# A change to a kernel

A Trainium2 kernel in raw Bass for eight cores. Each change is traced through the code before it is run; then its result is given, and at the end why.

## The inputs

The reference program's inputs, by name, type and shape, before any split over the cores:

~~~text
dense_ctx: float32 [512, 16]
ids: int32 [512, 39]
tbl_0: float32 [125000, 16]
tbl_1: float32 [1000, 16]
tbl_2: float32 [125000, 16]
tbl_3: float32 [125000, 16]
tbl_4: float32 [125000, 16]
tbl_5: float32 [125000, 16]
tbl_6: float32 [1250, 16]
tbl_7: float32 [1250, 16]
tbl_8: float32 [12500, 16]
tbl_9: float32 [1250, 16]
tbl_10: float32 [1000, 16]
tbl_11: float32 [12500, 16]
tbl_12: float32 [125000, 16]
tbl_13: float32 [125000, 16]
tbl_14: float32 [1000, 16]
tbl_15: float32 [1250, 16]
tbl_16: float32 [12500, 16]
tbl_17: float32 [1000, 16]
tbl_18: float32 [125000, 16]
tbl_19: float32 [12500, 16]
tbl_20: float32 [125000, 16]
tbl_21: float32 [125000, 16]
tbl_22: float32 [125000, 16]
tbl_23: float32 [125000, 16]
tbl_24: float32 [1000, 16]
tbl_25: float32 [125000, 16]
tbl_26: float32 [1000, 16]
tbl_27: float32 [12500, 16]
tbl_28: float32 [125000, 16]
tbl_29: float32 [12500, 16]
tbl_30: float32 [1250, 16]
tbl_31: float32 [1250, 16]
tbl_32: float32 [1000, 16]
tbl_33: float32 [1250, 16]
tbl_34: float32 [1250, 16]
tbl_35: float32 [12500, 16]
tbl_36: float32 [1250, 16]
tbl_37: float32 [12500, 16]
tbl_38: float32 [1250, 16]
W_top1: float32 [400, 512]
b_top1: float32 [512]
W_top2: float32 [512, 256]
b_top2: float32 [256]
W_top3: float32 [256, 1]
L0_rec_W0: float32 [128, 1521]
L0_rec_b0: float32 [128]
L0_rec_W1: float32 [128, 4992]
L0_rec_b1: float32 [128]
L0_rec_W2: float32 [128, 4992]
L0_rec_b2: float32 [128]
~~~

## The kernel

This version passes the check below.

~~~python
from contextlib import ExitStack
import numpy as np
import concourse.bass as bass
from concourse import mybir
ALU = mybir.AluOpType
ACT = mybir.ActivationFunctionType
AX_X = mybir.AxisListType.X
F32 = mybir.dt.float32
F32R = mybir.dt.float32r
I32 = mybir.dt.int32
CORES = 8
P = 128
BANK = 512
BATCH, F, D = 512, 39, 16
H = 128
B = BATCH // CORES
TILE_B = P // D
TILES = B // TILE_B
SINGLES = 2
GATHERS = 3
GATHER_F = F // GATHERS
ROWS = TILE_B * GATHER_F
NGATHER = TILES * GATHERS
SPREAD_GROUPS = [(2, 5), (5, TILES)]
def spread_group_of(t):
    return [a <= t < b for a, b in SPREAD_GROUPS].index(True)
NDELTA = (F + 1) // 2
PAIRS = NDELTA * F
CHUNK_DELTAS = P // F
PAIR_ROWS = CHUNK_DELTAS * F
PAIR_CHUNKS = -(-NDELTA // CHUNK_DELTAS)
PAD_PAIRS = PAIR_CHUNKS * PAIR_ROWS
QUAD_PARTS = [[(0, 2), (2, 4), (4, PAIR_CHUNKS)], [(0, 4), (4, PAIR_CHUNKS)]]
WRAPPED = F + NDELTA - 1
WRAPPED_ROWS = F + PAIR_CHUNKS * CHUNK_DELTAS - 1
WRAPPED_F = WRAPPED_ROWS - F - GATHER_F
JC = BANK // H
CHUNKS = -(-F // JC)
FIELDS = [list(range(c * JC, min(F, c * JC + JC))) for c in range(CHUNKS)]
VBANKS = 5
V_AT, SIDE_AT, QUAD_AT = [2, 3, 0, 1, 6], 4, [7, 5]
LAST_G2_AT, STRIPS = 2, 4
STRIP_B = TILE_B // STRIPS
STRIP = P // STRIPS
ACT_CHUNKS = [[1, 3, 5, 7, 9]] + [[2, 5, 8]] * 2 + [[1, 4, 6, 8]] * 4 + [[0, 2, 4]]
DVE_CHUNKS = [[c for c in range(CHUNKS) if c not in a] for a in ACT_CHUNKS]
NPROD = max(len(a) for a in ACT_CHUNKS)
G2_FIRST = 12
G2_FIELDS = [(0, G2_FIRST), (G2_FIRST, F + 1)]
FE = F + 1
K_TOP = 3
N1, N2 = 512, 256
M1, M2 = N1 // P, N2 // P
WIDE = 96
QUARTER = 32
QUARTERS = P // QUARTER
HALF_B = QUARTER
HALF_T = HALF_B // TILE_B
COL_B0, COL_B2, COL_BT1 = 0, 1, 2
COL_BT2 = COL_BT1 + M1
COL_WT3 = COL_BT2 + M2
NCOLS = COL_WT3 + M2
CONST_IDENT, CONST_TILE = 0, P
CONST_BSEL = CONST_TILE + TILE_B
CONST_JSEL = CONST_BSEL + TILE_B
CONST_FOLD = CONST_JSEL + GATHER_F
NCONST = CONST_FOLD + HALF_B
X0_AT = (PAIR_CHUNKS - QUAD_PARTS[1][0][1]) * P
SIDE_X1, SIDE_G2 = 0, P
SPREAD_EMB_AT = 0
PAIR_PRODUCTS_AT = 3
TURN_AT = 4
TURN_OUT_AT = 5
FORM_AT = {(0, 1): 1, (1, 0): 2, (2, 0): 3, (2, 7): 4, (3, 5): 5, (4, 3): 6, (5, 3): 7}
FIRST_AT = {(1, 1): 2, (2, 1): 3, (2, 8): 4, (3, 6): 5, (4, 4): 6, (5, 4): 7}
PRODUCTS_AT = {(1, 2): 2, (2, 2): 3, (2, 9): 4, (3, 8): 5, (4, 6): 6, (5, 6): 7}
G2_AT = {(2, 1): 0, (3, 1): 1, (4, 1): 2, (4, 9): 3, (5, 9): 4, (6, 9): 5, (7, 7): 6}
Z1_AT = 5
W2_AT = {6: (0, 2), 7: (4, 6, 8)}
LAYER0_FROM = [6, 5, 5] + [2] * (TILES - 3)
LAYER0_PARTS = [range(0, 3), range(3, 5), range(5, 7)]
SPREAD_IN = {3: 0, 6: 1}
Z3_TILE, Z3_AT = 6, 4
W1_AHEAD = [2] * 4 + [4] * (CHUNKS - 4)
LO_FIRST = 4
B1_AT = 4
WARM = [16, 4, 1, 0]
GATHER_STEPS = [9, 13, 17, 21, NGATHER]
def parts_done(t, n):
    return sum(len(QUAD_PARTS[u]) for u in range(t)) + n
def x0_done(t):
    return 2 * min(t, SINGLES) + max(t - SINGLES, 0) + 1
def dve_chunk(t, c):
    return c in DVE_CHUNKS[t]
def sums_done(t, c):
    before = sum(len(FIELDS[x]) for u in range(t) for x in DVE_CHUNKS[u])
    return before + sum(len(FIELDS[x]) for x in DVE_CHUNKS[t] if x <= c)
def muls_done(t, k):
    before = sum(len(FIELDS[x]) for u in range(t) for x in ACT_CHUNKS[u])
    return before + sum(len(FIELDS[x]) for x in ACT_CHUNKS[t][:k + 1])
def partials_done(t, i):
    return sum(len(ACT_CHUNKS[u]) + 1 for u in range(t)) + i
def build_program():
    return bass.Bass("TRN2", target_bir_lowering=False)
def bass_dlrm(nc, table, index, consts, cols, w0, b1, w1, w2, dense, wt1_h, wt1_d, wt2_h, y):
    ctx = ExitStack()
    with ctx:
        def sb(name, shape, dt=F32):
            return ctx.enter_context(nc.sbuf_tensor(name, shape, dt))
        def sem(name):
            return ctx.enter_context(nc.semaphore(name))
        index_raw = sb("index_raw", [ROWS, 2, NGATHER], I32)
        row_of = sb("row_of", [ROWS, NGATHER], I32)
        const_sb = sb("const_sb", [P, NCONST])
        col_sb = sb("col_sb", [P, NCOLS])
        ident = const_sb[:, CONST_IDENT:CONST_IDENT + P]
        tile_mask = const_sb[:, CONST_TILE:CONST_TILE + TILE_B]
        sample_mask = const_sb[0:ROWS, CONST_BSEL:CONST_BSEL + TILE_B]
        parts_fold = const_sb[:, CONST_FOLD:CONST_FOLD + HALF_B]
        field_select = const_sb[0:ROWS, CONST_JSEL:CONST_JSEL + GATHER_F]
        b1_row = sb("b1_row", [P, H])
        emb = sb("emb", [ROWS, NGATHER, D])
        emb_spread = sb("emb_spread", [ROWS, SINGLES, GATHERS, TILE_B, D])
        x0 = sb("x0", [P, TILES, WRAPPED])
        spread = sb("spread", [P, TILES, TILE_B, FE])
        quad_t = sb("quad_t", [P, 2, PAD_PAIRS])
        quad = sb("quad", [PAIR_ROWS, 2, PAIR_CHUNKS * P])
        w0_raw = sb("w0_raw", [PAIR_ROWS, 2, PAIR_CHUNKS * H])
        x0_rows = nc.dram_tensor("x0_rows", (TILES - SINGLES, WRAPPED_ROWS, P), F32, kind="Internal").ap()
        pair_second = w0_raw
        choose = sb("choose", [F, CHUNK_DELTAS, F])
        w0_sum = sb("w0_sum", [PAIR_ROWS, PAIR_CHUNKS * H])
        w_raw = sb("w_raw", [P, F * H])
        w1_hi = sb("w1_hi", [P, F * H], F32R)
        w1_lo = sb("w1_lo", [P, F * H], F32R)
        w2_sb = sb("w2_sb", [P, F * H])
        x1_hi = sb("x1_hi", [P, TILES, P], F32R)
        x1_lo = sb("x1_lo", [P, TILES, P], F32R)
        acc = sb("acc", [P, 2, 2 * H])
        prod = sb("prod", [P, 2, NPROD, JC * H])
        partial = sb("partial", [P, 2, JC * H])
        x2 = sb("x2", [P, 2, H])
        g2_flat = sb("g2_flat", [P, F * B + WIDE])
        g2_sb = g2_flat[:, 0:FE * B].rearrange("p (j b) -> p j b", b=B)
        z2 = g2_flat[:, F * B:F * B + WIDE]
        b0_x16 = sb("b0_x16", [P, 1])
        b2_x16 = sb("b2_x16", [P, 1])
        z1_raw = sb("z1_raw", [P, B])
        z1 = sb("z1", [P, WIDE])
        z3_parts = sb("z3_parts", [P, 2, H])
        z3 = sb("z3", [P, WIDE])
        dense_sb = sb("dense_sb", [D, WIDE])
        wt1 = sb("wt1", [P, K_TOP, N1])
        wt1_dense = sb("wt1_dense", [D, N1])
        wt2 = sb("wt2", [P, M1, N2])
        h1 = sb("h1", [P, M1, WIDE])
        h2 = sb("h2", [P, M2, WIDE])
        y_row = sb("y_row", [1, B])
        ps = ctx.enter_context(nc.psum_tensor("ps", [P, 8, BANK], F32))
        side = ps[:, SIDE_AT, :]
        quad_ps = [ps[:, at, :] for at in QUAD_AT]
        def v(g):
            return ps[:, V_AT[g % VBANKS], :]
        x0_ps = quad_ps[1][:, X0_AT:X0_AT + F]
        def quad_part_ps(t, a, b):
            half = QUAD_PARTS[1][0][1]
            if t == 0 and a < QUAD_PARTS[0][0][1]:
                return v(1)[0:PAIR_ROWS, a * P:b * P]
            if a < half:
                return quad_ps[0][0:PAIR_ROWS, a * P:b * P]
            return quad_ps[1][0:PAIR_ROWS, (a - half) * P:(b - half) * P]
        idle_ps = v(0)[:, 0:P]
        pair_first = quad_ps[1][0:PAIR_ROWS, 0:P]
        x1_ps = [side[:, SIDE_X1:SIDE_X1 + P] if t < SINGLES else quad_ps[0][:, 0:P] for t in range(TILES)]
        g2_ps = side[:, SIDE_G2:SIDE_G2 + TILE_B * FE]
        g2_last_ps = ps[:, LAST_G2_AT:LAST_G2_AT + STRIPS, 0:STRIP_B * FE]
        h1_ps = [(quad_ps[0] if c < M1 // 2 else v(2))[:, (c % 2) * WIDE:(c % 2 + 1) * WIDE] for c in range(M1)]
        z3_parts_ps = [quad_ps[1][:, 0:H], v(3)[:, 0:H]]
        z3_ps = [quad_ps[1][:, H:H + HALF_B], v(3)[:, H:H + HALF_B]]
        h2_ps = [v(4)[:, 0:WIDE], side[:, 0:WIDE]]
        y_ps = quad_ps[1][0:1, 0:WIDE]
        s_index, s_const, s_cols, s_b1, s_w0 = (sem(n) for n in ("s_index", "s_const", "s_cols", "s_b1", "s_w0"))
        s_w1 = [sem(f"s_w1_{c}") for c in range(CHUNKS)]
        s_w2 = sem("s_w2")
        s_top, s_out = sem("s_top"), sem("s_out")
        s_field = [[sem(f"s_field{t}_{n}") for n in range(GATHERS)] for t in range(SINGLES)]
        s_gathered = [sem(f"s_gathered{t}") for t in range(SINGLES, TILES)]
        s_x0_rows = [sem(f"s_x0_rows{t}") for t in range(SINGLES, TILES)]
        s_pairs = [sem(f"s_pairs{t}") for t in range(SINGLES, TILES)]
        s_row_of = sem("s_row_of")
        s_ready = sem("s_ready")
        s_zeros = sem("s_zeros")
        s_w0_sum = sem("s_w0_sum")
        s_w1_hi, s_w1_lo = sem("s_w1_hi"), sem("s_w1_lo")
        s_scaled = sem("s_scaled")
        s_emb_spread = sem("s_emb_spread")
        s_x0_ps = sem("s_x0_ps")
        s_x0 = sem("s_x0")
        s_spread = sem("s_spread")
        s_spread_group = sem("s_spread_group")
        s_quad_t = sem("s_quad_t")
        s_quad_ps = sem("s_quad_ps")
        s_quad = sem("s_quad")
        s_quad_rows = sem("s_quad_rows")
        s_first = sem("s_first")
        s_choose = sem("s_choose")
        s_x1_ps = sem("s_x1_ps")
        s_x1_hi, s_x1_lo = sem("s_x1_hi"), sem("s_x1_lo")
        s_z1 = sem("s_z1")
        s_v = sem("s_v")
        s_sum = sem("s_sum")
        s_mul = sem("s_mul")
        s_partial = sem("s_partial")
        s_x2 = sem("s_x2")
        s_g2_ps = sem("s_g2_ps")
        s_g2 = sem("s_g2")
        s_g2_last = sem("s_g2_last")
        s_z1_full = sem("s_z1_full")
        s_z3_parts_ps, s_z3_parts = sem("s_z3_parts_ps"), sem("s_z3_parts")
        s_z3_ps, s_z3 = sem("s_z3_ps"), sem("s_z3")
        s_h1_ps, s_h2_ps, s_y_ps = sem("s_h1_ps"), sem("s_h2_ps"), sem("s_y_ps")
        s_h1_act, s_h1_dve, s_h2_act, s_h2_dve = (sem(n) for n in ("s_h1_act", "s_h1_dve", "s_h2_act", "s_h2_dve"))
        s_y = sem("s_y")
        def chunk_cols(c):
            return slice(FIELDS[c][0] * H, (FIELDS[c][-1] + 1) * H)
        block = ctx.enter_context(nc.Block())
        @block.sync
        def _(sp):
            sp.dma_start(index_raw[:, :, :], index).then_inc(s_index, 16)
            sp.dma_start(const_sb[:, :], consts).then_inc(s_const, 16)
            sp.dma_start(w0_raw[:, :, :], w0).then_inc(s_w0, 16)
            sp.dma_start(col_sb[:, :], cols).then_inc(s_cols, 16)
            for c in range(CHUNKS):
                if c >= W1_AHEAD[c]:
                    sp.wait_ge(s_w1[c - W1_AHEAD[c]], 16)
                if c == B1_AT:
                    sp.dma_start(b1_row[:, :], b1.broadcast_to([P, H])).then_inc(s_b1, 16)
                sp.dma_start(w_raw[:, chunk_cols(c)], w1[:, chunk_cols(c)]).then_inc(s_w1[c], 16)
            def lay_w2(c):
                a, b = FIELDS[c][0] * H, (FIELDS[c + 1][-1] + 1) * H
                sp.dma_start(w2_sb[:, a:b], w2[:, a:b]).then_inc(s_w2, 16)
            def lay_rows(t):
                g = t * GATHERS
                sp.wait_ge(s_gathered[t - SINGLES], 16 * GATHERS)
                sp.dma_start(x0_rows[t - SINGLES, 0:F, :].rearrange("(g f) (b d) -> (f b) g d", g=GATHERS, d=D),
                             emb[:, g:g + GATHERS, :]).then_inc(s_x0_rows[t - SINGLES], 16)
                for at, one, n in ((F, g, GATHER_F), (F + GATHER_F, g + 1, WRAPPED_F)):
                    sp.dma_start(x0_rows[t - SINGLES, at:at + n, :].rearrange("f (b d) -> (f b) d", d=D),
                                 emb[0:n * TILE_B, one, :]).then_inc(s_x0_rows[t - SINGLES], 16)
            def lay_pairs(t):
                rows = x0_rows[t - SINGLES, :, :]
                sp.wait_ge(s_x0_rows[t - SINGLES], 48)
                if t - 2 >= SINGLES:
                    sp.wait_ge(s_quad_rows, t - 1 - SINGLES)
                else:
                    sp.wait_ge(s_w0_sum, 1)
                for e in range(CHUNK_DELTAS):
                    second = bass.AP(tensor=rows.tensor, offset=rows.offset + e * P,
                                     ap=[[P, F], [CHUNK_DELTAS * P, PAIR_CHUNKS], [1, P]])
                    sp.dma_start(pair_second[e * F:(e + 1) * F, t % 2, :].rearrange("j (c p) -> j c p", p=P),
                                 second).then_inc(s_pairs[t - SINGLES], 16)
            for t in range(SINGLES, TILES):
                lay_rows(t)
                lay_pairs(t)
                for c in W2_AT.get(t, ()):
                    lay_w2(c)
            sp.wait_ge(s_zeros, 1)
            sp.dma_start(dense_sb[:, 0:B], dense).then_inc(s_top, 16)
            sp.dma_start(wt1_dense[:, :], wt1_d).then_inc(s_top, 16)
            sp.dma_start(wt1[:, :, :], wt1_h).then_inc(s_top, 16)
            sp.dma_start(wt2[:, :, :], wt2_h).then_inc(s_top, 16)
            sp.wait_ge(s_y, 1)
            sp.dma_start(y, y_row[:, :]).then_inc(s_out, 16)
            sp.wait_ge(s_out, 16)
        @block.gpsimd
        def _(pool):
            def gather(g):
                t, n = divmod(g, GATHERS)
                nc.gpsimd.indirect_dma_start(
                    emb[:, g, :], None, table, bass.IndirectOffsetOnAxis(row_of[:, g:g + 1], 0)).then_inc(
                        s_field[t][n] if t < SINGLES else s_gathered[t - SINGLES], 16)
            def spread_x0(t):
                pool.wait_ge(s_x0, x0_done(t))
                pool.wait_ge(s_ready, 1)
                nc.gpsimd.tensor_tensor(
                    spread[:, t, :, 0:F], tile_mask.unsqueeze(2).broadcast_to([P, TILE_B, F]),
                    x0[:, t, 0:F].unsqueeze(1).broadcast_to([P, TILE_B, F]), ALU.mult).then_inc(s_spread, 1)
            def sum_products(t, gathers):
                into, last = partial[:, t % 2, :], len(ACT_CHUNKS[t]) - 1
                gathers = list(gathers)
                for k in range(1, last + 1):
                    w = len(FIELDS[ACT_CHUNKS[t][k]]) * H
                    if k > 1:
                        pool.wait_ge(s_partial, partials_done(t, k - 1))
                    elif t >= 2:
                        pool.wait_ge(s_x2, t - 1)
                    pool.wait_ge(s_mul, muls_done(t, k))
                    nc.gpsimd.tensor_tensor(into[:, 0:w], prod[:, t % 2, 0, 0:w] if k == 1 else into[:, 0:w],
                                            prod[:, t % 2, k, 0:w], ALU.add).then_inc(s_partial, 1)
                    if gathers:
                        gather(gathers.pop(0))
                pool.wait_ge(s_partial, partials_done(t, last))
                nc.gpsimd.tensor_tensor(into[:, 0:2 * H], into[:, 0:2 * H], into[:, 2 * H:4 * H],
                                        ALU.add).then_inc(s_partial, 1)
                for g in gathers:
                    gather(g)
            def finish_x2(t):
                into = partial[:, t % 2, :]
                pool.wait_ge(s_partial, partials_done(t, len(ACT_CHUNKS[t])))
                if t < TILES - 1:
                    pool.wait_ge(s_sum, sums_done(t, CHUNKS))
                    nc.gpsimd.tensor_tensor(into[:, 0:2 * H], into[:, 0:2 * H], acc[:, t % 2, :],
                                            ALU.add).then_inc(s_partial, 1)
                    pool.wait_ge(s_partial, partials_done(t + 1, 0))
                if t >= 2:
                    pool.wait_ge(s_g2_ps, t - 1)
                nc.gpsimd.tensor_tensor(x2[:, t % 2, :], into[:, 0:H], into[:, H:2 * H], ALU.add).then_inc(s_x2, 1)
            for one in (z1, z2, z3, dense_sb):
                nc.gpsimd.memset(one[:, B:WIDE], 0.0)
            for several in (h1, h2):
                ins = nc.gpsimd.memset(several[:, :, B:WIDE], 0.0)
            ins.then_inc(s_zeros, 1)
            pool.wait_ge(s_index, 16)
            nc.gpsimd.tensor_tensor(row_of[:, :], index_raw[:, 0, :], index_raw[:, 1, :], ALU.add).then_inc(s_row_of, 1)
            pool.wait_ge(s_row_of, 1)
            for g in range(GATHER_STEPS[0]):
                if g == SINGLES * GATHERS:
                    pool.wait_ge(s_x1_ps, 1)
                gather(g)
            pool.wait_ge(s_const, 16)
            for t in range(TILES):
                if t < SINGLES:
                    spread_x0(t)
                sum_products(t, range(GATHER_STEPS[t], GATHER_STEPS[t + 1]) if t < len(GATHER_STEPS) - 1 else ())
                finish_x2(t)
        @block.scalar
        def _(act):
            def w1_high(c):
                act.wait_ge(s_w1[c], 16)
                nc.scalar.activation(w1_hi[:, chunk_cols(c)], w_raw[:, chunk_cols(c)], ACT.Copy).then_inc(s_w1_hi, 1)
            def copy_x0(t):
                act.wait_ge(s_x0_ps, t + 1)
                nc.scalar.activation(x0[:, t, 0:F], x0_ps, ACT.Copy).then_inc(s_x0, 1)
                if t < SINGLES:
                    nc.scalar.activation(x0[:, t, F:WRAPPED], x0_ps[:, 0:WRAPPED - F], ACT.Copy).then_inc(s_x0, 1)
            def spread_part(group, n):
                a, b = SPREAD_GROUPS[group]
                if n == 0:
                    act.wait_ge(s_ready, 1)
                    act.wait_ge(s_x0, x0_done(b - 1))
                nc.scalar.activation(spread[:, a:b, n, 0:F], x0[:, a:b, 0:F], ACT.Copy,
                                     scale=tile_mask[:, n:n + 1]).then_inc(s_spread_group, 1)
            def copy_quad(t):
                for part, (a, b) in enumerate(QUAD_PARTS[t]):
                    act.wait_ge(s_quad_ps, parts_done(t, part + 1))
                    nc.scalar.activation(quad[:, t % 2, a * P:b * P], quad_part_ps(t, a, b), ACT.Copy).then_inc(s_quad, 1)
            def x1_high(t):
                if t == 0:
                    act.wait_ge(s_cols, 16)
                act.wait_ge(s_x1_ps, t + 1)
                nc.scalar.activation(x1_hi[:, t, :], x1_ps[t], ACT.Identity,
                                     bias=col_sb[:, COL_B0:COL_B0 + 1]).then_inc(s_x1_hi, 1)
            def products(t, c):
                k = ACT_CHUNKS[t].index(c)
                act.wait_ge(s_v, t * CHUNKS + c + 1)
                if t >= 2 and k == 0:
                    act.wait_ge(s_x2, t - 1)
                for x, j in enumerate(FIELDS[c]):
                    nc.scalar.activation(prod[:, t % 2, k, x * H:(x + 1) * H],
                                         v(t * CHUNKS + c)[:, x * H:(x + 1) * H],
                                         ACT.Copy, scale=x0[:, t, j:j + 1]).then_inc(s_mul, 1)
            def g2_out(t):
                act.wait_ge(s_g2_ps, t + 1)
                nc.scalar.activation(g2_sb[:, :, t * TILE_B:(t + 1) * TILE_B],
                                     g2_ps.rearrange("p (b j) -> p j b", b=TILE_B), ACT.Copy).then_inc(s_g2, 1)
            def z3_out(half):
                act.wait_ge(s_z3_parts_ps, half + 1)
                nc.scalar.activation(z3_parts[:, half, :], z3_parts_ps[half], ACT.Copy).then_inc(s_z3_parts, 1)
            def z3_full(half):
                act.wait_ge(s_z3_ps, half + 1)
                nc.scalar.activation(z3[:, half * HALF_B:(half + 1) * HALF_B], z3_ps[half], ACT.Identity,
                                     bias=b2_x16[:, 0:1]).then_inc(s_z3, 1)
            act.wait_ge(s_const, 16)
            nc.scalar.activation(choose[:, :, :], ident[0:F, 0:F].unsqueeze(1).broadcast_to([F, CHUNK_DELTAS, F]),
                                 ACT.Copy).then_inc(s_choose, 1)
            for c in range(2):
                w1_high(c)
            copy_x0(0)
            w1_high(2)
            copy_quad(0)
            w1_high(3)
            x1_high(0)
            nc.scalar.mul(b0_x16[:, :], col_sb[:, COL_B0:COL_B0 + 1], float(D)).then_inc(s_scaled, 1)
            nc.scalar.mul(b2_x16[:, :], col_sb[:, COL_B2:COL_B2 + 1], float(D)).then_inc(s_scaled, 1)
            for t in range(TILES):
                for c in range(CHUNKS):
                    if t == 0 and c + LO_FIRST < CHUNKS:
                        w1_high(c + LO_FIRST)
                    if c == TURN_OUT_AT and t + 1 < SINGLES:
                        copy_quad(t + 1)
                    if t in SPREAD_IN and c < TILE_B:
                        spread_part(SPREAD_IN[t], c)
                    if (t, c - 1) in FORM_AT:
                        copy_x0(FORM_AT[t, c - 1])
                    if c == LAYER0_FROM[t] + len(LAYER0_PARTS) and t + 1 < TILES:
                        x1_high(t + 1)
                    if not dve_chunk(t, c):
                        products(t, c)
                    if (t, c) in G2_AT:
                        g2_out(G2_AT[t, c])
                    if (t, c) == (Z3_TILE, 7):
                        z3_out(0)
                    if (t, c) == (Z3_TILE, 9):
                        z3_full(0)
                    if (t, c) == (TILES - 1, Z1_AT):
                        act.wait_ge(s_z1, TILES)
                        act.wait_ge(s_scaled, 2)
                        nc.scalar.activation(z1[:, 0:B], z1_raw[:, :], ACT.Identity,
                                             bias=b0_x16[:, 0:1]).then_inc(s_z1_full, 1)
            z3_out(1)
            z3_full(1)
            act.wait_ge(s_h1_ps, 1)
            for c in range(M1 // 2):
                nc.scalar.activation(h1[:, c, 0:B], h1_ps[c][:, 0:B], ACT.Relu,
                                     bias=col_sb[:, COL_BT1 + c:COL_BT1 + c + 1]).then_inc(s_h1_act, 1)
            act.wait_ge(s_h2_ps, 1)
            nc.scalar.activation(h2[:, 0, 0:B], h2_ps[0][:, 0:B], ACT.Relu, bias=col_sb[:, COL_BT2:COL_BT2 + 1]).then_inc(s_h2_act, 1)
            act.wait_ge(s_y_ps, 1)
            nc.scalar.activation(y_row[:, :], y_ps[:, 0:B], ACT.Copy).then_inc(s_y, 1)
        @block.vector
        def _(dve):
            def w1_low(c):
                dve.wait_ge(s_w1_hi, c + 1)
                nc.vector.tensor_tensor(w1_lo[:, chunk_cols(c)], w_raw[:, chunk_cols(c)], w1_hi[:, chunk_cols(c)].bitcast(F32),
                                        ALU.subtract).then_inc(s_w1_lo, 1)
            def spread_emb(t):
                if t == 0:
                    dve.wait_ge(s_const, 16)
                for n in range(GATHERS):
                    dve.wait_ge(s_field[t][n], 16)
                    nc.vector.tensor_tensor(
                        emb_spread[:, t, n, :, :],
                        emb[0:ROWS, t * GATHERS + n, :].unsqueeze(1).broadcast_to([ROWS, TILE_B, D]),
                        sample_mask.unsqueeze(2).broadcast_to([ROWS, TILE_B, D]), ALU.mult).then_inc(s_emb_spread, 1)
            def pair_products(t):
                dve.wait_ge(s_x0, x0_done(t) + 1)
                one = x0[:, t, 0:F]
                for part in QUAD_PARTS[t]:
                    a, b = part[0] * CHUNK_DELTAS, min(part[1] * CHUNK_DELTAS, NDELTA)
                    shifted = bass.AP(tensor=one.tensor, offset=one.offset + a, ap=[one.ap[0], [1, b - a], [1, F]])
                    nc.vector.tensor_tensor(
                        quad_t[:, t % 2, a * F:b * F].rearrange("p (e j) -> p e j", j=F),
                        one.unsqueeze(1).broadcast_to([P, b - a, F]), shifted, ALU.mult).then_inc(s_quad_t, 1)
            def row_products(t):
                dve.wait_ge(s_pairs[t - SINGLES], 16 * CHUNK_DELTAS)
                dve.wait_ge(s_first, t - SINGLES + 1)
                dve.wait_ge(s_x1_ps, t - 1)
                nc.vector.tensor_tensor(
                    quad[:, t % 2, :].rearrange("q (c p) -> q c p", p=P),
                    pair_second[:, t % 2, :].rearrange("q (c p) -> q c p", p=P),
                    pair_first.unsqueeze(1).broadcast_to([PAIR_ROWS, PAIR_CHUNKS, P]),
                    ALU.mult).then_inc(s_quad_rows, 1)
            def x1_low(t):
                dve.wait_ge(s_x1_hi, t + 1)
                nc.vector.scalar_tensor_tensor(out=x1_lo[:, t, :], in0=x1_ps[t], scalar=col_sb[:, COL_B0:COL_B0 + 1],
                                               in1=x1_hi[:, t, :].bitcast(F32), op0=ALU.add,
                                               op1=ALU.subtract).then_inc(s_x1_lo, 1)
                nc.vector.tensor_reduce(z1_raw[:, t * TILE_B:(t + 1) * TILE_B],
                                        x1_ps[t].rearrange("p (b d) -> p b d", d=D), AX_X, ALU.add).then_inc(s_z1, 1)
            def sums(t, c):
                done = sums_done(t, c) - len(FIELDS[c])
                k = done - sums_done(t, -1)
                dve.wait_ge(s_v, t * CHUNKS + c + 1)
                if t == 0 and k == 0:
                    dve.wait_ge(s_b1, 16)
                if k == 0 and t >= 2:
                    dve.wait_ge(s_x2, t - 1)
                for x, j in enumerate(FIELDS[c]):
                    into = acc[:, t % 2, (k % 2) * H:(k % 2) * H + H]
                    term = v(t * CHUNKS + c)[:, x * H:(x + 1) * H]
                    weight = x0[:, t, j:j + 1]
                    if k >= 2:
                        dve.wait_ge(s_sum, done - 1)
                    if k == 1:
                        nc.vector.tensor_scalar(into, term, weight, None, ALU.mult).then_inc(s_sum, 1)
                    else:
                        nc.vector.scalar_tensor_tensor(out=into, in0=term, scalar=weight,
                                                       in1=b1_row[:, :] if k == 0 else into,
                                                       op0=ALU.mult, op1=ALU.add).then_inc(s_sum, 1)
                    k += 1
                    done += 1
            for slot in range(2):
                nc.vector.memset(quad_t[:, slot, PAIRS:PAD_PAIRS], 0.0)
            dve.wait_ge(s_const, 16)
            nc.vector.tensor_copy(spread[:, :, :, F], tile_mask.unsqueeze(1).broadcast_to([P, TILES, TILE_B])).then_inc(s_ready, 1)
            dve.wait_ge(s_w0, 16)
            nc.vector.tensor_tensor(w0_sum[:, :], w0_raw[:, 0, :], w0_raw[:, 1, :], ALU.add).then_inc(s_w0_sum, 1)
            w1_low(0)
            spread_emb(0)
            w1_low(1)
            pair_products(0)
            w1_low(2)
            w1_low(3)
            x1_low(0)
            for t in range(TILES):
                for c in range(CHUNKS):
                    if t == 0 and c + LO_FIRST < CHUNKS:
                        w1_low(c + LO_FIRST)
                    if c == SPREAD_EMB_AT and t + 1 < SINGLES:
                        spread_emb(t + 1)
                    if c == PAIR_PRODUCTS_AT and t + 1 < SINGLES:
                        pair_products(t + 1)
                    if dve_chunk(t, c):
                        sums(t, c)
                    if c == LAYER0_FROM[t] + len(LAYER0_PARTS) and t + 1 < TILES:
                        x1_low(t + 1)
                    if (t, c) in PRODUCTS_AT:
                        row_products(PRODUCTS_AT[t, c])
            t = TILES - 1
            dve.wait_ge(s_g2_ps, TILES)
            for n, (a, b) in enumerate(G2_FIELDS):
                nc.vector.tensor_copy(
                    g2_sb[:, a:b, t * TILE_B:(t + 1) * TILE_B].rearrange("p j (s b) -> p s j b", b=STRIP_B),
                    g2_last_ps.rearrange("p s (b j) -> p s j b", b=STRIP_B)[:, :, a:b, :]).then_inc(s_g2_last, 1)
            dve.wait_ge(s_h1_ps, 2)
            for c in range(M1 // 2, M1):
                nc.vector.tensor_scalar(h1[:, c, 0:B], h1_ps[c][:, 0:B], col_sb[:, COL_BT1 + c:COL_BT1 + c + 1], 0.0,
                                        ALU.add, ALU.max).then_inc(s_h1_dve, 1)
            dve.wait_ge(s_h2_ps, 2)
            nc.vector.tensor_scalar(h2[:, 1, 0:B], h2_ps[1][:, 0:B], col_sb[:, COL_BT2 + 1:COL_BT2 + 2], 0.0,
                                    ALU.add, ALU.max).then_inc(s_h2_dve, 1)
        @block.tensor
        def _(pe):
            def form_x0(t):
                if t >= SINGLES:
                    pe.wait_ge(s_quad, parts_done(SINGLES, 0))
                    pe.wait_ge(s_x0, x0_done(t) - 1)
                    if t > SINGLES:
                        pe.wait_ge(s_quad_rows, t - SINGLES)
                elif t > 0:
                    pe.wait_ge(s_quad, parts_done(t, 0))
                if t < SINGLES:
                    for n in range(GATHERS):
                        pe.wait_ge(s_emb_spread, t * GATHERS + n + 1)
                        ins = nc.tensor.matmul(x0_ps[:, n * GATHER_F:(n + 1) * GATHER_F],
                                               emb_spread[:, t, n, :, :].rearrange("r b d -> r (b d)"), field_select,
                                               start=True, stop=True)
                else:
                    pe.wait_ge(s_pairs[t - SINGLES], 16 * CHUNK_DELTAS)
                    ins = nc.tensor.transpose(x0_ps, pair_second[0:F, t % 2, 0:P], ident[0:F, 0:F])
                ins.then_inc(s_x0_ps, 1)
            def form_first(t):
                pe.wait_ge(s_choose, 1)
                pe.wait_ge(s_x0, x0_done(t))
                if t > SINGLES:
                    pe.wait_ge(s_quad_rows, t - SINGLES)
                nc.tensor.matmul(pair_first, choose[:, :, :].rearrange("r e j -> r (e j)"),
                                 pair_second[0:F, t % 2, 0:P], start=True, stop=True).then_inc(s_first, 1)
            def turn_pairs(t):
                if t > 0:
                    pe.wait_ge(s_quad, parts_done(t, 0))
                    pe.wait_ge(s_x0, x0_done(t) + 1)
                for part, (a, b) in enumerate(QUAD_PARTS[t]):
                    pe.wait_ge(s_quad_t, parts_done(t, part + 1))
                    for c in range(a, b):
                        ins = nc.tensor.transpose(quad_part_ps(t, c, c + 1),
                                                  quad_t[:, t % 2, c * PAIR_ROWS:(c + 1) * PAIR_ROWS], ident)
                    ins.then_inc(s_quad_ps, 1)
            def layer0(t, chunks):
                if t == 0:
                    pe.wait_ge(s_w0_sum, 1)
                elif chunks[0] == 0:
                    if t == SINGLES:
                        pe.wait_ge(s_quad, parts_done(SINGLES, 0))
                    else:
                        pe.wait_ge(s_z1, t)
                for c in chunks:
                    if t < SINGLES:
                        pe.wait_ge(s_quad, parts_done(t, [c < b for a, b in QUAD_PARTS[t]].index(True) + 1))
                    else:
                        pe.wait_ge(s_quad_rows, t - SINGLES + 1)
                    ins = nc.tensor.matmul(x1_ps[t], w0_sum[:, c * H:(c + 1) * H], quad[:, t % 2, c * P:(c + 1) * P],
                                           start=(c == 0), stop=(c == PAIR_CHUNKS - 1))
                if chunks[-1] == PAIR_CHUNKS - 1:
                    ins.then_inc(s_x1_ps, 1)
            def layer1(t, c):
                g = t * CHUNKS + c
                if c == 0:
                    pe.wait_ge(s_x1_hi, t + 1)
                if t == 0:
                    pe.wait_ge(s_w1_lo, c + 1)
                if g >= VBANKS:
                    u, e = divmod(g - VBANKS, CHUNKS)
                    if dve_chunk(u, e):
                        pe.wait_ge(s_sum, sums_done(u, e))
                    else:
                        pe.wait_ge(s_mul, muls_done(u, ACT_CHUNKS[u].index(e)))
                out = v(g)[:, 0:len(FIELDS[c]) * H]
                nc.tensor.matmul(out, x1_hi[:, t, :], w1_hi[:, chunk_cols(c)], start=True, stop=False)
                nc.tensor.matmul(out, x1_hi[:, t, :], w1_lo[:, chunk_cols(c)], start=False, stop=False)
                if c == 0:
                    pe.wait_ge(s_x1_lo, t + 1)
                nc.tensor.matmul(out, x1_lo[:, t, :], w1_hi[:, chunk_cols(c)], start=False, stop=True).then_inc(s_v, 1)
            def form_g2(t):
                if t < SINGLES:
                    pe.wait_ge(s_spread, t + 1)
                else:
                    pe.wait_ge(s_spread_group, TILE_B * (spread_group_of(t) + 1))
                if t == 0:
                    pe.wait_ge(s_z1, SINGLES)
                else:
                    pe.wait_ge(s_g2, t)
                pe.wait_ge(s_x2, t + 1)
                nc.tensor.matmul(g2_ps, x2[:, t % 2, :], spread[:, t, :, :].rearrange("p b j -> p (b j)"),
                                 start=True, stop=True).then_inc(s_g2_ps, 1)
            def last_g2(term, first=False, last=False):
                t = TILES - 1
                for n in range(STRIPS):
                    rows = slice(n * STRIP, (n + 1) * STRIP)
                    ins = nc.tensor.matmul(
                        g2_last_ps[:, n, :], term[rows, :],
                        spread[rows, t, n * STRIP_B:(n + 1) * STRIP_B, :].rearrange("p b j -> p (b j)"),
                        start=first, stop=last)
                return ins
            def z3_terms(half, fields):
                for j in fields:
                    q = j % QUARTERS
                    ins = nc.tensor.matmul(z3_parts_ps[half][q * QUARTER:(q + 1) * QUARTER, :],
                                           g2_sb[:, j, half * HALF_B:(half + 1) * HALF_B], w2_sb[:, j * H:(j + 1) * H],
                                           start=(j < QUARTERS), stop=(j >= F - QUARTERS))
                if fields[-1] == F - 1:
                    ins.then_inc(s_z3_parts_ps, 1)
            def fold_z3(half):
                pe.wait_ge(s_z3_parts, half + 1)
                nc.tensor.matmul(z3_ps[half], z3_parts[:, half, :], parts_fold, start=True, stop=True).then_inc(s_z3_ps, 1)
            def keep_warm(n):
                for _ in range(n):
                    nc.tensor.matmul(idle_ps, ident, ident, start=True, stop=True)
            pe.wait_ge(s_const, 16)
            keep_warm(WARM[0])
            form_x0(0)
            keep_warm(WARM[1])
            turn_pairs(0)
            keep_warm(WARM[2])
            layer0(0, range(PAIR_CHUNKS))
            keep_warm(WARM[3])
            for t in range(TILES):
                for c in range(CHUNKS):
                    layer1(t, c)
                    if c == TURN_AT and t + 1 < SINGLES:
                        turn_pairs(t + 1)
                    if 0 <= c - LAYER0_FROM[t] < len(LAYER0_PARTS) and t + 1 < TILES:
                        layer0(t + 1, LAYER0_PARTS[c - LAYER0_FROM[t]])
                    if (t, c) in FORM_AT:
                        form_x0(FORM_AT[t, c])
                    if (t, c) in FIRST_AT:
                        form_first(FIRST_AT[t, c])
                    if (t, c) == (Z3_TILE, Z3_AT):
                        pe.wait_ge(s_w2, 16 * (CHUNKS // 2))
                        pe.wait_ge(s_g2, HALF_T)
                        pe.wait_ge(s_quad_rows, TILES - SINGLES)
                        z3_terms(0, range(F))
                    if (t, c) == (Z3_TILE, 8):
                        fold_z3(0)
                    if (t, c) in G2_AT:
                        form_g2(G2_AT[t, c])
            def add_z2(chunks):
                for c in chunks:
                    nc.tensor.matmul(h1_ps[c], wt1[:, 1, c * P:(c + 1) * P], z2[:, :], start=False, stop=False,
                                     skip_group_check=True)
            pe.wait_ge(s_zeros, 1)
            pe.wait_ge(s_z1_full, 1)
            pe.wait_ge(s_top, 64)
            pe.wait_ge(s_z3, 1)
            def add_dense(chunks):
                for c in chunks:
                    nc.tensor.matmul(h1_ps[c], wt1_dense[:, c * P:(c + 1) * P], dense_sb[:, :], start=False, stop=False,
                                     skip_group_check=True)
            def add_z1(chunks):
                for c in chunks:
                    nc.tensor.matmul(h1_ps[c], wt1[:, 0, c * P:(c + 1) * P], z1[:, :], start=(c % 2 == 0), stop=False,
                                     skip_group_check=True)
            add_z1(range(M1 // 2))
            add_dense(range(M1 // 2))
            pe.wait_ge(s_sum, sums_done(TILES - 1, 7))
            add_z1(range(M1 // 2, M1))
            t, added = TILES - 1, sums_done(TILES - 1, CHUNKS)
            last_half = (added - sums_done(t, -1) - 1) % 2
            pe.wait_ge(s_spread_group, TILE_B * len(SPREAD_GROUPS))
            pe.wait_ge(s_g2, TILES - 1)
            pe.wait_ge(s_mul, muls_done(t, len(ACT_CHUNKS[t]) - 1))
            pe.wait_ge(s_sum, added - 1)
            last_g2(acc[:, t % 2, (1 - last_half) * H:(2 - last_half) * H], first=True)
            pe.wait_ge(s_x2, TILES)
            last_g2(x2[:, t % 2, :])
            pe.wait_ge(s_sum, added)
            last_g2(acc[:, t % 2, last_half * H:(last_half + 1) * H], last=True).then_inc(s_g2_ps, 1)
            add_dense(range(M1 // 2, M1))
            pe.wait_ge(s_g2, TILES - 1)
            for n, (a, b) in enumerate(G2_FIELDS):
                pe.wait_ge(s_g2_last, n + 1)
                z3_terms(1, range(a, min(b, F)))
            add_z2(range(M1 // 2))
            fold_z3(1)
            add_z2(range(M1 // 2, M1))
            pe.wait_ge(s_z3, 2)
            for c in range(M1):
                ins = nc.tensor.matmul(h1_ps[c], wt1[:, 2, c * P:(c + 1) * P], z3[:, :], start=False, stop=True,
                                       skip_group_check=True)
                if c % 2 == 1:
                    ins.then_inc(s_h1_ps, 1)
            for c in range(M2):
                for k in range(M1):
                    if c == 0 and k < M1 // 2:
                        pe.wait_ge(s_h1_act, k + 1)
                    elif c == 0:
                        pe.wait_ge(s_h1_dve, k - M1 // 2 + 1)
                    ins = nc.tensor.matmul(h2_ps[c], wt2[:, k, c * P:(c + 1) * P], h1[:, k, :], start=(k == 0),
                                           stop=(k == M1 - 1))
                ins.then_inc(s_h2_ps, 1)
            for k in range(M2):
                pe.wait_ge(s_h2_dve if k else s_h2_act, 1)
                ins = nc.tensor.matmul(y_ps, col_sb[:, COL_WT3 + k:COL_WT3 + k + 1], h2[:, k, :], start=(k == 0),
                                       stop=(k == M2 - 1))
            ins.then_inc(s_y_ps, 1)
def constants():
    out = np.zeros((P, NCONST), np.float32)
    out[:, CONST_IDENT:CONST_IDENT + P] = np.eye(P, dtype=np.float32)
    for p in range(P):
        out[p, CONST_TILE + p // D] = 1.0
        out[p, CONST_FOLD + p % HALF_B] = 1.0
    for r in range(ROWS):
        out[r, CONST_BSEL + r % TILE_B] = 1.0
        out[r, CONST_JSEL + r // TILE_B] = 1.0
    return out
def gather_layout(fields):
    parts = fields.reshape(TILES, TILE_B, GATHERS, GATHER_F)
    return np.ascontiguousarray(parts.transpose(3, 1, 0, 2).reshape(ROWS, NGATHER))
def pair_layout(w):
    rows = np.zeros((PAD_PAIRS, H), np.float32)
    for q in range(PAIRS):
        delta, j = divmod(q, F)
        rows[q] = w[:, j, (j + delta) % F]
    return rows.reshape(PAIR_CHUNKS, PAIR_ROWS, H).transpose(1, 0, 2).reshape(PAIR_ROWS, PAIR_CHUNKS * H)
def columns(a):
    return np.asarray(a).reshape(-1, P).T
def kernel(**inputs):
    from concourse.bass_utils import run_bass_kernel_spmd as run
    nc = build_program()
    maps = [{} for _ in range(CORES)]
    def given(name, each):
        each = [np.ascontiguousarray(a) for a in each]
        for c in range(CORES):
            maps[c][f"in_{name}_dram"] = each[c % len(each)]
        return nc.dram_tensor(f"in_{name}_dram", each[0].shape, mybir.dt.from_np(each[0].dtype), kind="ExternalInput").ap()
    tables = [np.asarray(inputs[f"tbl_{j}"]) for j in range(F)]
    starts = np.cumsum([0] + [len(a) for a in tables[:-1]]).astype(np.int32)
    ids = np.asarray(inputs["ids"]).reshape(CORES, B, F)
    first_rows = gather_layout(np.broadcast_to(starts, (B, F)))
    index = [np.stack([gather_layout(ids[c]), first_rows], axis=1) for c in range(CORES)]
    w0 = np.asarray(inputs["L0_rec_W0"]).reshape(H, F, F)
    w0_turned = pair_layout(w0.transpose(0, 2, 1))
    w0_turned = w0_turned.copy()
    for q in range(F):
        w0_turned[q % PAIR_ROWS, (q // PAIR_ROWS) * H:(q // PAIR_ROWS + 1) * H] = 0.0
    w0_both = np.stack([pair_layout(w0), w0_turned], axis=1)
    w1 = np.asarray(inputs["L0_rec_W1"]).reshape(H, F, H).transpose(2, 1, 0).reshape(H, F * H)
    w2 = np.asarray(inputs["L0_rec_W2"]).reshape(H, F, H).transpose(2, 1, 0).reshape(H, F * H)
    cols = np.concatenate([columns(inputs[k]) for k in ("L0_rec_b0", "L0_rec_b2", "b_top1", "b_top2", "W_top3")], axis=1)
    dense = np.asarray(inputs["dense_ctx"]).reshape(CORES, B, D).transpose(0, 2, 1)
    wt1 = np.asarray(inputs["W_top1"])
    wt2 = np.asarray(inputs["W_top2"])
    y = nc.dram_tensor("out_y_dram", (1, B), F32, kind="ExternalOutput").ap()
    bass_dlrm(
        nc, given("table", [np.concatenate(tables, axis=0)]), given("index", index), given("consts", [constants()]),
        given("cols", [cols]), given("w0", [w0_both]), given("b1", [np.asarray(inputs["L0_rec_b1"]).reshape(1, H)]),
        given("w1", [w1]), given("w2", [w2]), given("dense", list(dense)),
        given("wt1", [wt1[:K_TOP * P].reshape(K_TOP, P, N1).transpose(1, 0, 2)]), given("wt1_dense", [wt1[K_TOP * P:]]),
        given("wt2", [wt2.reshape(M1, P, N2).transpose(1, 0, 2)]), y)
    r = run(nc, maps, core_ids=list(range(CORES)))
    return np.concatenate([r.results[c]["out_y_dram"] for c in range(CORES)], axis=0).reshape(BATCH, 1)
~~~

## The check

Each version is built for the chip and then run in the instruction-level simulator with its race detector on. The run must end, and the outputs must be finite and agree with the reference within bounds. A version can fail by a data race, a semaphore race, a deadlock, NaN or inf, wrong values, a read of memory that it has not written, or a refusal by the build. The simulator fills memory that was never written with NaN and refuses most reads of bytes that still belong to an earlier tile. The race detector takes semaphore waits and drains, with what follows from them, as order. Queue order serves between TensorE's matmuls and transposes, except in the row-tile case below; on another engine it does not order a compute instruction's write after an earlier compute instruction's read, whatever the distance. It also counts as data races, when nothing orders them, two engines on one PSUM bank and 32-partition quadrant, reads included; two matmuls from different row tiles of one tiling mode into one bank and quadrant; and two Pool instructions in which different Q7 cores both read or both write the same 16 partitions, the cores being counted from each operand's start partition. A wait on an engine's compute instruction covers its earlier compute instructions. Most reads of SBUF or PSUM bytes last written under another tensor's name are refused, padding included.

## Change 1, to the kernel above

~~~diff
--- before.py
+++ after.py
@@ -71,21 +71,21 @@
 PAIR_PRODUCTS_AT = 3
 TURN_AT = 4
 TURN_OUT_AT = 5
-FORM_AT = {(0, 1): 1, (1, 0): 2, (2, 0): 3, (2, 7): 4, (3, 5): 5, (4, 3): 6, (5, 3): 7}
-FIRST_AT = {(1, 1): 2, (2, 1): 3, (2, 8): 4, (3, 6): 5, (4, 4): 6, (5, 4): 7}
-PRODUCTS_AT = {(1, 2): 2, (2, 2): 3, (2, 9): 4, (3, 8): 5, (4, 6): 6, (5, 6): 7}
-G2_AT = {(2, 1): 0, (3, 1): 1, (4, 1): 2, (4, 9): 3, (5, 9): 4, (6, 9): 5, (7, 7): 6}
+FORM_AT = {(0, 1): 1, (1, 0): 2, (2, 0): 3, (3, 0): 4, (4, 0): 5, (5, 0): 6, (5, 6): 7}
+PRODUCTS_AT = {(1, 2): 2, (2, 1): 3, (3, 1): 4, (4, 1): 5, (5, 1): 6, (5, 7): 7}
+G2_AT = {(2, 1): 0, (3, 1): 1, (4, 1): 2, (4, 9): 3, (5, 9): 4, (7, 1): 5, (7, 7): 6}
 Z1_AT = 5
 W2_AT = {6: (0, 2), 7: (4, 6, 8)}
-LAYER0_FROM = [6, 5, 5] + [2] * (TILES - 3)
+LAYER0_FROM = [6, 5] + [4] * (TILES - 2)
 LAYER0_PARTS = [range(0, 3), range(3, 5), range(5, 7)]
-SPREAD_IN = {3: 0, 6: 1}
+SPREAD_IN = {3: (0, 2), 6: (1, 0)}
 Z3_TILE, Z3_AT = 6, 4
 W1_AHEAD = [2] * 4 + [4] * (CHUNKS - 4)
 LO_FIRST = 4
 B1_AT = 4
 WARM = [16, 4, 1, 0]
-GATHER_STEPS = [9, 13, 17, 21, NGATHER]
+GATHERS_HELD = 12
+GATHER_STEPS = [15, 15, 18, 21, NGATHER]
 def parts_done(t, n):
     return sum(len(QUAD_PARTS[u]) for u in range(t)) + n
 def x0_done(t):
@@ -128,7 +128,7 @@
         w0_raw = sb("w0_raw", [PAIR_ROWS, 2, PAIR_CHUNKS * H])
         x0_rows = nc.dram_tensor("x0_rows", (TILES - SINGLES, WRAPPED_ROWS, P), F32, kind="Internal").ap()
         pair_second = w0_raw
-        choose = sb("choose", [F, CHUNK_DELTAS, F])
+        choose = sb("choose", [PAIR_ROWS, CHUNK_DELTAS, F])
         w0_sum = sb("w0_sum", [PAIR_ROWS, PAIR_CHUNKS * H])
         w_raw = sb("w_raw", [P, F * H])
         w1_hi = sb("w1_hi", [P, F * H], F32R)
@@ -323,7 +323,7 @@
             pool.wait_ge(s_index, 16)
             nc.gpsimd.tensor_tensor(row_of[:, :], index_raw[:, 0, :], index_raw[:, 1, :], ALU.add).then_inc(s_row_of, 1)
             pool.wait_ge(s_row_of, 1)
-            for g in range(GATHER_STEPS[0]):
+            for g in range(GATHERS_HELD):
                 if g == SINGLES * GATHERS:
                     pool.wait_ge(s_x1_ps, 1)
                 gather(g)
@@ -331,6 +331,9 @@
             for t in range(TILES):
                 if t < SINGLES:
                     spread_x0(t)
+                if t == 0:
+                    for g in range(GATHERS_HELD, GATHER_STEPS[0]):
+                        gather(g)
                 sum_products(t, range(GATHER_STEPS[t], GATHER_STEPS[t + 1]) if t < len(GATHER_STEPS) - 1 else ())
                 finish_x2(t)
         @block.scalar
@@ -340,6 +343,8 @@
                 nc.scalar.activation(w1_hi[:, chunk_cols(c)], w_raw[:, chunk_cols(c)], ACT.Copy).then_inc(s_w1_hi, 1)
             def copy_x0(t):
                 act.wait_ge(s_x0_ps, t + 1)
+                if t >= SINGLES:
+                    act.wait_ge(s_first, t - SINGLES + 1)
                 nc.scalar.activation(x0[:, t, 0:F], x0_ps, ACT.Copy).then_inc(s_x0, 1)
                 if t < SINGLES:
                     nc.scalar.activation(x0[:, t, F:WRAPPED], x0_ps[:, 0:WRAPPED - F], ACT.Copy).then_inc(s_x0, 1)
@@ -381,7 +386,8 @@
                 nc.scalar.activation(z3[:, half * HALF_B:(half + 1) * HALF_B], z3_ps[half], ACT.Identity,
                                      bias=b2_x16[:, 0:1]).then_inc(s_z3, 1)
             act.wait_ge(s_const, 16)
-            nc.scalar.activation(choose[:, :, :], ident[0:F, 0:F].unsqueeze(1).broadcast_to([F, CHUNK_DELTAS, F]),
+            nc.scalar.activation(choose[:, :, :],
+                                 ident[0:PAIR_ROWS, 0:F].unsqueeze(1).broadcast_to([PAIR_ROWS, CHUNK_DELTAS, F]),
                                  ACT.Copy).then_inc(s_choose, 1)
             for c in range(2):
                 w1_high(c)
@@ -398,8 +404,8 @@
                         w1_high(c + LO_FIRST)
                     if c == TURN_OUT_AT and t + 1 < SINGLES:
                         copy_quad(t + 1)
-                    if t in SPREAD_IN and c < TILE_B:
-                        spread_part(SPREAD_IN[t], c)
+                    if t in SPREAD_IN and 0 <= c - SPREAD_IN[t][1] < TILE_B:
+                        spread_part(SPREAD_IN[t][0], c - SPREAD_IN[t][1])
                     if (t, c - 1) in FORM_AT:
                         copy_x0(FORM_AT[t, c - 1])
                     if c == LAYER0_FROM[t] + len(LAYER0_PARTS) and t + 1 < TILES:
@@ -454,6 +460,7 @@
             def row_products(t):
                 dve.wait_ge(s_pairs[t - SINGLES], 16 * CHUNK_DELTAS)
                 dve.wait_ge(s_first, t - SINGLES + 1)
+                dve.wait_ge(s_x0, x0_done(t))
                 dve.wait_ge(s_x1_ps, t - 1)
                 nc.vector.tensor_tensor(
                     quad[:, t % 2, :].rearrange("q (c p) -> q c p", p=P),
@@ -547,15 +554,12 @@
                                                start=True, stop=True)
                 else:
                     pe.wait_ge(s_pairs[t - SINGLES], 16 * CHUNK_DELTAS)
-                    ins = nc.tensor.transpose(x0_ps, pair_second[0:F, t % 2, 0:P], ident[0:F, 0:F])
+                    ins = nc.tensor.matmul(x0_ps, pair_second[:, t % 2, 0:P], ident[0:PAIR_ROWS, 0:F], start=True, stop=True)
                 ins.then_inc(s_x0_ps, 1)
             def form_first(t):
                 pe.wait_ge(s_choose, 1)
-                pe.wait_ge(s_x0, x0_done(t))
-                if t > SINGLES:
-                    pe.wait_ge(s_quad_rows, t - SINGLES)
                 nc.tensor.matmul(pair_first, choose[:, :, :].rearrange("r e j -> r (e j)"),
-                                 pair_second[0:F, t % 2, 0:P], start=True, stop=True).then_inc(s_first, 1)
+                                 pair_second[:, t % 2, 0:P], start=True, stop=True).then_inc(s_first, 1)
             def turn_pairs(t):
                 if t > 0:
                     pe.wait_ge(s_quad, parts_done(t, 0))
@@ -653,8 +657,8 @@
                         layer0(t + 1, LAYER0_PARTS[c - LAYER0_FROM[t]])
                     if (t, c) in FORM_AT:
                         form_x0(FORM_AT[t, c])
-                    if (t, c) in FIRST_AT:
-                        form_first(FIRST_AT[t, c])
+                        if FORM_AT[t, c] >= SINGLES:
+                            form_first(FORM_AT[t, c])
                     if (t, c) == (Z3_TILE, Z3_AT):
                         pe.wait_ge(s_w2, 16 * (CHUNKS // 2))
                         pe.wait_ge(s_g2, HALF_T)
~~~

### Trace

1. Hunks in order.
- Tables: `FORM_AT` moves, `FIRST_AT` goes, and `PRODUCTS_AT`, `G2_AT` and `LAYER0_FROM` move. `SPREAD_IN` holds (group, first chunk). `GATHERS_HELD = 12`, and `GATHER_STEPS` changes.
- `choose` grows from 39 to 117 partitions.
- Pool: 12 gathers up front, then g = 12..14 after `spread_x0(0)`.
- ACT: `copy_x0` waits on `s_first`; `choose` is filled from `ident[0:117, 0:39]`; `spread_part` gets an offset.
- DVE: `row_products` waits on `s_x0`.
- PE: `form_x0` uses a matmul with K=117, `form_first` loses two waits and reads 117 rows, and it is called directly after `form_x0`.

2. Constants. NDELTA=20, CHUNK_DELTAS=3, PAIR_ROWS=117, PAIR_CHUNKS=7, CHUNKS=10, TILES=8. `X0_AT` = 3*128 = 384. `quad_ps[1]` is bank 5: `pair_first` holds columns 0..127 on 117 partitions, `x0_ps` columns 384..422 on 128 partitions. They are disjoint but share a bank.

3. Are the new matmuls legal, with the same values? `matmul(x0_ps, pair_second[:, t % 2, 0:P], ident[0:PAIR_ROWS, 0:F])`: lhsT [117,128], rhs [117,39], out [128,39]. Entry (p,j) is the sum over k of pair_second[k,p]*ident[k,j], which is pair_second[j,p]; that row is x0 field j (e=0, chunk 0). For `form_first`, `choose` as lhsT is [117,117] with rows 39..116 zero, so output row (e,j) is pair_second[j]. The old result returns.

4. Rows 39..116 now meet zeros; could they hold NaN or unwritten bytes? `lay_pairs` writes `pair_second[e*F:(e+1)*F, t % 2, :]` for e=0,1,2, all 117 rows. The DRAM source reaches row 2+38+18 = 58, and WRAPPED_ROWS=59 is filled by pieces 0..38, 39..51 and 52..58. `pe.wait_ge(s_pairs[t - SINGLES], 16 * CHUNK_DELTAS)` is 48, all three DMAs, and stands in `form_x0` immediately before `form_first` on the same engine. `choose` is written whole by ACT before `s_choose`. Closed, with no growth in bytes per partition.

5. Bank 5 with two waits gone. `form_first(t)` no longer waits for the x0 copy: can ACT read `x0_ps` while PE writes `pair_first`? The page on PSUM in the Trainium skill makes any two engines on one bank and quadrant a collision, even at disjoint columns. ACT now has `act.wait_ge(s_first, t - SINGLES + 1)`: for t=2 value 1, for t=7 value 6, each the count after that tile's `form_first`. ACT therefore starts after both matmuls.

6. Can DVE's read of `pair_first` meet ACT's read of `x0_ps`? Reads collide too. `dve.wait_ge(s_x0, x0_done(t))`: x0_done(2)=5, and tiles 0 and 1 give two increments each, so 5 is the copy of tile 2; x0_done(7)=10 is the last copy. The order is PE, ACT, DVE.

7. And the next PE write? `form_x0(t)` waits `s_quad_rows >= t-2` for t>2, which is `row_products(t-1)` finished, and `s_x0 >= x0_done(t)-1`. For t=2 it waits `s_quad` 3+2=5 (bank 5 drained of tile 1's pairs) and s_x0 4. The removed `form_first` wait on `s_quad_rows` is repeated by that preceding `form_x0`. `z3_terms(0)` waits s_quad_rows 6, i.e. `row_products(7)`, which itself waits for copy 7. Row tiles: both contractions of 117 span all four 32-row groups, so these two matmuls are not separate row tiles in bank 5. `start=True` of `form_first` clears written-bits only, and `x0_ps` accumulates nothing further.

8. Buffer reuse in `pair_second`. `lay_pairs(4)` waits s_quad_rows 1 = `row_products(2)`, which waited s_first 1, covering both PE reads of slot 0. `lay_pairs(7)` waits 4 = `row_products(5)`. For `quad`, `row_products(t)` still waits s_x1_ps t-1, meaning `layer0(t-2)` read its slot.

9. Who now orders x0 before its readers, with `form_first`'s wait removed? DVE `sums(t, ...)` comes after `row_products(t)` on DVE, which waits for s_x0. ACT `products(t, ...)` follows `x1_high(t)`, whose s_x1_ps comes from `layer0(t)`, which waits on `row_products(t)`. `spread_part` has its own s_x0 wait: group 0 starts at (3,2), needs x0_done(4)=7, and copy 4 is at ACT (3,1). Group 1 at (6,0) needs 10, and copy 7 is at (5,7). Offsets: c=2..9 gives n=0..7, and c=0..7 gives n=0..7.

10. Deadlock, tile 2. PE (1,0): `form_x0(2)` and first; ACT (1,1): copy; DVE (1,2): products; PE (1,5): `layer0(2)` waits s_quad_rows 1. ACT x1_high(2) and DVE x1_low(2) come at c=8. No cycle. The pairs need g=6..8, waiting only on s_x1_ps 1.

11. Middle, t=3. PE (3,0) forms 4, needing row_products(3) from DVE (2,1). DVE (3,1) needs s_x1_ps 3, `layer0(3)` at PE (2,4..6). PE (3,4) `layer0(4)` chunk 0 needs s_z1 4, x1_low(3) at DVE (2,7).

12. Tile 5 forms twice. PE (5,0) forms 6 and DVE (5,1) multiplies; PE (5,4..6) `layer0(6)` wants s_quad_rows 5 and s_z1 6 (DVE (4,7)). In iteration (5,6) `layer0` precedes `form_x0(7)`, which wants s_quad_rows 5 and s_x0 9. ACT (5,7): copy 7, then x1_high(6). DVE (5,7): sums, x1_low(6), then `row_products(7)` with s_x1_ps 6. PE (6,4) `layer0(7)` wants s_quad_rows 6 and s_z1 7. All come earlier in program order.

13. Gathers. Counts: 0..11, 12..14, empty, 15..17, 18..20, 21..23: each once. Tile 4's gathers follow `spread_x0(0)`, which needs copy 0 and s_ready. Tile 7's come in Pool tile 3, whose preceding `finish_x2(2)` needs s_g2_ps 1 from PE (2,1); `form_x0(7)` is at (5,6). SP runs `lay_pairs(7)` on s_quad_rows 4 (DVE (4,1)), then the last w2 loads, before PE (6,4).

14. `G2_AT`: does moving tile 5 to (7,1) starve Pool? `finish_x2(6)` needs s_g2_ps 5, given at (5,9). `finish_x2(7)` needs 6, given at (7,1), so x2 slot 1 is not overwritten early. `form_g2(6)` at (7,7) needs s_x2 7 and s_g2 6 (ACT (7,1)). `form_g2(2)` at (4,1) needs 8 spread parts, the last at ACT (3,9); `form_g2(5)` needs 16, the last at ACT (6,7). `z3_terms(0)` needs s_g2 4, given at (4,9). Nothing waits on later work.

15. `FIRST_AT` has no remaining use in the printed code, and `SPREAD_IN` is unpacked in its only use. `FORM_AT[0,1]` = 1 skips `form_first`, so s_first ends at 6, as every wait expects.

16. Weighing: no fault found. The riskiest access is ACT's read of `x0_ps` beside PE's write of `pair_first` in bank 5, closed by `act.wait_ge(s_first, t - SINGLES + 1)`; the DVE side is closed by `dve.wait_ge(s_x0, x0_done(t))`. The forecast is a pass.

Verdict before the run: it passes the check (chance of passing: 93 in 100).

### Result

The version passed the check. It also gave the right result on a Trainium2 chip.

## Why change 1 passed

A near version failed with a data race:

~~~text
PsumBankConflict: PSUM bank conflict (core 0): Activation READ(ps) and the earlier PE WRITE(ps) both use PSUM bank 5, partitions 0-31, and nothing orders them: the earlier instruction is PE instruction #90 and engine Activation is only synchronized with PE instructions through #89.
Prior Instruction I-1287 :  PE Matmult out=[dt.float32@ps_set+2560:[[4096, 117], [1, 128]]] in=[dt.float32@w0_raw_set:[[1792, 117], [1, 128]], dt.float32@choose_set:[[117, 117], [1, 117]]] start_tensor_calc=True stop_tensor_calc=True tile_size=(128, 128) tile_position=(0, 0)  update:S[s_first]++1
[cut]
~~~

From that version to this one:

~~~diff
--- before.py
+++ after.py
@@ -344,4 +344,6 @@
             def copy_x0(t):
                 act.wait_ge(s_x0_ps, t + 1)
+                if t >= SINGLES:
+                    act.wait_ge(s_first, t - SINGLES + 1)
                 nc.scalar.activation(x0[:, t, 0:F], x0_ps, ACT.Copy).then_inc(s_x0, 1)
                 if t < SINGLES:
~~~

The weak place is PSUM bank 5. `form_first` now follows `form_x0` on PE at once, without its old wait on `s_x0`, so PE can write `pair_first` (columns 0 to 127) while ACT copies `x0_ps` (columns 384 to 422). The bytes are disjoint, but the check counts two engines on one bank and quadrant as a race, reads included. The Trainium skill's PSUM page calls the same overlap a hardware collision.

`act.wait_ge(s_first, t - SINGLES + 1)` holds the copy until that tile's `form_first` completes. The near version lacks only this line and its `if`. Its message names PE #90, the matmul that updates `s_first`, against an Activation READ in bank 5, with Activation synchronized only through #89, likely the matmul that raised `s_x0_ps`. The output offset 2560 is 5*512, the start of bank 5. The moving operand begins at offset 0 of `w0_raw`, which fits any even tile; counting the matmuls and transposes in PE program order makes #89 `form_x0(2)` and #90 `form_first(2)`, so the pair is likely tile 2's.

On the other side, `dve.wait_ge(s_x0, x0_done(t))` keeps DVE's read of `pair_first` behind ACT's copy, and `form_x0`'s waits on `s_quad_rows` and `s_x0` hold the next PE write. A version without the DVE wait was not run. Widening to 117 rows is safe: three DMAs fill all rows before `s_pairs` reaches 48, and `choose` is zero in rows 39 to 116.

The trace in hindsight. The forecast was right. Step 5 decided it, with steps 6 and 7 for DVE and the next PE write; the near message confirms step 5's line.

Step 11 is false: "needs s_x1_ps 3, `layer0(3)` at PE (2,4..6)". The third increment is `layer0(2)`, at PE (1,5) to (1,7); `layer0(3)` gives the fourth. The true source is earlier, so the absence of a cycle stands.

Step 10's "waiting only on s_x1_ps 1" is false: those gathers also follow Pool's waits on `s_index` and `s_row_of`, and `lay_pairs(2)` waits on `s_w0_sum`.

The result settles the deadlock doubts of steps 10 to 14 and the full-row operands of step 4.

To carry over. When PE writes that share a PSUM bank and 32-partition quadrant are issued back to back by dropping a wait, check that every other engine then reading any column of that bank and quadrant waits for the last of those writes, and that two engines reading there are ordered against each other.
